# A change to a kernel

A Trainium2 kernel in raw Bass. Each change is traced through the code before it is run; then its result is given, and at the end why.

## The inputs

From the reference program:

~~~python
kernel_name = 'mk_sandwich_d2_jaxref_r8_a6d8a6'
~~~

The reference program's inputs, by name, type and shape:

~~~text
L0_attn_x: float32 [2, 512, 512]
L0_attn_wq: float32 [512, 512]
L0_attn_wk: float32 [512, 512]
L0_attn_wv: float32 [512, 512]
L0_attn_wo: float32 [512, 512]
L0_ffn_gate_w: float32 [1376, 512]
L0_ffn_up_w: float32 [1376, 512]
L0_ffn_down_w: float32 [512, 1376]
L0_ffn_gate_a: float32 [16, 512]
L0_ffn_gate_b: float32 [1376, 16]
L0_ffn_up_a: float32 [16, 512]
L0_ffn_up_b: float32 [1376, 16]
L0_ffn_down_a: float32 [16, 1376]
L0_ffn_down_b: float32 [512, 16]
L1_attn_Win: float32 [64, 512]
L1_attn_bin: float32 [64]
L1_attn_ln1_w: float32 [4, 64]
L1_attn_ln1_b: float32 [4, 64]
L1_attn_phz_re: float32 [4, 64]
L1_attn_phz_im: float32 [4, 64]
L1_attn_lc_re: float32 [4, 64]
L1_attn_lc_im: float32 [4, 64]
L1_attn_sc_lin: float32 [4, 64]
L1_attn_ln2_w: float32 [4, 64]
L1_attn_ln2_b: float32 [4, 64]
L1_attn_W1: float32 [4, 256, 64]
L1_attn_b1: float32 [4, 256]
L1_attn_W2: float32 [4, 64, 256]
L1_attn_b2: float32 [4, 64]
L1_attn_lnl_w: float32 [64]
L1_attn_lnl_b: float32 [64]
L1_attn_Wout: float32 [512, 64]
L1_attn_bout: float32 [512]
L1_ffn_w1: int32 [5504, 64]
L1_ffn_s1: float32 [11008]
L1_ffn_w2: int32 [5504, 64]
L1_ffn_s2: float32 [11008]
L1_ffn_w3: int32 [5504, 64]
L1_ffn_s3: float32 [11008]
~~~

## The kernel

This version passes the check below. Parts that the changes do not touch are left out, as marked.

~~~python
from collections import defaultdict
from contextlib import ExitStack
import concourse.bass as bass
from concourse import mybir
F32 = mybir.dt.float32
F32R = mybir.dt.float32r
BF16 = mybir.dt.bfloat16
I32 = mybir.dt.int32
ALU = mybir.AluOpType
ACT = mybir.ActivationFunctionType
AX_X = mybir.AxisListType.X
P = 128
B, S, D = 2, 512, 512
N = B * S
NT = N // P
TB = S // P
KD = D // P
H, HD = 32, 16
NPAIR = H // 2
F = 1376
HT = [(k * P, min(P, F - k * P)) for k in range((F + P - 1) // P)]
GROUPS = [(0, 4), (4, 8), (8, 11)]
RING = 5
STAGED = 6
CHUNKS = ((0, 4, 1, 5), (2, 6, 3, 7))
ORD = CHUNKS[0] + CHUNKS[1]
PROBS = 6
RANK = 16
GROUP4 = 64
C = 64
DEPTH, DFF = 4, 256
EPS = 1e-5
HALF = S // 2
TURN_LOW, TURN_HIGH = 32, 16
def sandwich(nc, a, out):
    es = ExitStack()
    sems = {}
    def sem(name):
        if name not in sems:
            sems[name] = es.enter_context(nc.semaphore(name))
        return sems[name]
    def sb(ctx, name, shape, dt=F32):
        return ctx.enter_context(nc.sbuf_tensor(name, shape, dt))
    with es:
# ... lines 45 to 48 left out
        xt_hi = sb(es, "xt_hi", [P, KD, N], F32R)
        xt_lo = sb(es, "xt_lo", [P, KD, N], F32R)
# ... lines 51 to 57 left out
        neghalf = sb(es, "neghalf", [P, 4])
        bnst = sb(es, "bnst", [P, 6])
        mv = sb(es, "mv", [P, 8, NT, 2])
        ve = sb(es, "ve", [P, 8, NT])
        rstd = sb(es, "rstd", [P, 8, NT])
        xn = sb(es, "xn", [P, 2, D])
        shifts = sb(es, "shifts", [P, 5, 2], I32)
        low_rows = sb(es, "low_rows", [P, 3])
# ... lines 66 to 69 left out
            w_hi = sb(at, "w_hi", [P, 3, KD, D], F32R)
            w_lo = sb(at, "w_lo", [P, 3, KD, D], F32R)
# ... lines 72 to 89 left out
                o_lo = sb(sub, "o_lo", [P, 2, KD, P], F32R)
        ff = ExitStack()
        with ff:
# ... lines 93 to 97 left out
            carry = sb(ff, "carry", [P, 4, DEPTH])
            negmean, shift_x, off = (sb(ff, name, [P, NT]) for name in ("negmean", "shift_x", "off"))
            off_tmp = sb(ff, "off_tmp", [P, 3, NT])
# ... lines 101 to 106 left out
            lora_x = sb(ff, "lora_x", [P, 2, D], F32R)
            lora_x_hi = sb(ff, "lora_x_hi", [P, D], F32R)
            turns = sb(ff, "turns", [P, DEPTH, 2, HALF])
            wd_hi = sb(ff, "wd_hi", [P, RING, D], F32R)
            wd_lo = sb(ff, "wd_lo", [P, RING, D], F32R)
            h_hi = sb(ff, "h_hi", [P, RING, D], F32R)
# ... lines 113 to 116 left out
            h_lo = sb(ff, "h_lo", [P, RING, D], F32R)
# ... lines 118 to 123 left out
            with ExitStack() as mx:
                g1 = sb(mx, "g1", [P, 2, B, HALF])
                ht, hb, hn, active, cos_in, sin_in, cos_out, sin_out = (
                    sb(mx, name, [P, HALF]) for name in ("ht", "hb", "hn", "active", "cos_in", "sin_in", "cos_out", "sin_out"))
                dscl = sb(mx, "dscl", [P, DEPTH, P])
# ... lines 129 to 136 stand in the diff
                b1 = sb(mx, "b1", [P, DEPTH, 2])
                last = sb(mx, "last", [P, 2])
                mbn = sb(mx, "mbn", [P, 4, 6])
# ... lines 140 to 149 stand in the diff
        ONE, TWO, TURN, FLIP, PV, PLACE, STACK, ALSO = range(8)
        FIRST_WO = [tau for tau in range(NT) if ORD[tau] < TB]
        THEN_WO = [tau for tau in range(NT) if ORD[tau] >= TB]
# ... lines 153 to 158 left out
        for m in range(-1, NQ + 1):
# ... lines 160 to 162 left out
            todo = [(TURN, int(m < 0), 0), (TURN, int(m < 0), 1), (STACK, stack, 0), (TWO, now_a, 0), (ONE, next_a, 3), (PLACE, now_b, 0),
# ... lines 164 to 170 left out
            if m == NQ - 1:
                todo = [(TWO, now_a, 0), (PLACE, now_b, 0), (TWO, now_a, 1), *first_wo(0, 0), (PV, m - 1, 3), (TWO, now_b, 0), *first_wo(0, 1),
# ... lines 173 to 181 left out
        RINGED = [e for e in PERIODS if e[0] in (ONE, TWO, FLIP)]
        nth = {}
        for what in (ONE, TWO, FLIP):
# ... lines 185 to 195 left out
        COMBOS = ((0, 0), (0, 1), (1, 0))
# ... lines 197 to 235 left out
        NM = len(HT)
        STEPS = [(s, ch, m) for s in (1, 3) for ch in range(2) for m in range(NM)]
        PRODUCTS = [(s, ch, m, g) for s, ch, m in STEPS for g in range(2)]
        TILES = [(s, ch, m, c) for s, ch, m in STEPS for c in range(3)]
# ... lines 240 to 252 left out
        plan, todo = {}, {}
        def put(engine, us, *event, after=(), rank=1, lag=0.15):
            plan[event] = (engine, us, after, rank, lag)
        def xn_free(s, tau):
# ... lines 257 to 262 stand in the diff
            if s == 2:
                return []
            if tau % TB >= 2:
                return [("xt_mix", 1, tau - 1)]
# ... lines 267 to 283 stand in the diff
            else:
# ... lines 285 to 314 stand in the diff
                    put("DVE", 0.3, "affine", ch, n + 1, k, after=(("h_turn", ch, n + 1, k),), rank=0)
# ... lines 316 to 329 stand in the diff
        def wout_bank_free(tau):
            return {1: [("gate", tau // TB, 2 * DEPTH - 1, 1, 1)], 3: [("xt_lo", 2, tau - 3)]}.get(tau % TB, [])
        last_main = [None]
        def main(us, *event, after=()):
            put("PE", us, *event, after=[*after, last_main[0]], rank=2, lag=0.0)
            last_main[0] = event
# ... lines 336 to 338 left out
        def weights(s, ch, m):
            n = STEPS.index((s, ch, m))
            for c in range(3):
                w = TILES.index((s, ch, m, c))
                free = [("w_lo",) + TILES[w - STAGED]] + [("d_keep", TILES[w - STAGED][2])] * (TILES[w - STAGED][3] == 2) if w >= STAGED else []
                put("SP", 0.6, "w_in", s, ch, m, c, after=free + ([("q_keep", m, c)] if s == 3 else []), lag=6.0 if s == 1 else 9.0)
                ready = ("w_in", s, ch, m, c)
                if c == 2 and s == 1 and ch == 0:
# ... lines 347 to 349 left out
                    ready = ("merge", m)
                if c < 2:
                    free = [("gate_up",) + STEPS[n - 2] + (c, 2)] if n >= 2 else []
# ... lines 353 to 372 stand in the diff
            for n, (j, m) in enumerate(order):
                tau = TB * ch + j
                start = []
                if (j, m) == next(e for e in order if e[0] == j):
                    before = ("part", s, tau - 2) if gq == 0 else ("sum", s, tau - 2) if gq == 1 else ("y_full", s, tau - 2)
                    if j < 2:
                        before = (EVICT[(gq - 1) % 3], s if gq or ch else 1, (TB * ch if gq else TB * ch - TB) + j + 2)
                        if gq == 0 and ch == 0 and s == 3:
                            before = ("y_full", 1, TB + j + 2)
# ... lines 382 to 390 left out
        def wo_product(n):
            tau = THEN_WO[n]
# ... lines 393 to 399 stand in the diff
            for m in range(NM):
                weights(s, ch, m)
# ... lines 402 to 407 left out
            for j in range(TB):
                boundary(s, TB * ch + j, ("y_full", s, TB * ch + j))
        for i in range(3):
# ... lines 411 to 423 stand in the diff
                wo_product(n - 1)
        wo_product(len(THEN_WO) - 1)
        for tau in range(NT):
            boundary(0, tau, ("y_wo", tau))
        for i in range(3):
# ... lines 429 to 437 stand in the diff
                put("DVE", 1.4, which, k, after=((which, k - 1), ("p_abs",) if which == "p_low" else ("p_low", 4)), rank=3)
        for l in range(DEPTH):
            for k in range(2):
# ... lines 441 to 458 stand in the diff
        FLOW, ends = [], {}
        idle = dict.fromkeys(("PE", "ACT", "DVE", "POOL", "SP"), 0.0)
        users = defaultdict(list)
        missing = {}
        for nth_put, (e, (engine, us, deps, rank, lag)) in enumerate(plan.items()):
            deps = {d for d in deps if d in plan}
            missing[e] = len(deps)
# ... lines 466 to 474 stand in the diff
            idle[engine] = begin + us
            ends[e] = begin + us
# ... lines 477 to 489 left out
        def after(engine, e, *producer):
            assert order_of[producer] < order_of[e], (e, producer)
            engine.wait_ge(sem(producer[0]), counted[producer])
# ... lines 493 to 499 left out
        def wout_bank(tau):
            return bank[(5, 6, 7, 5)[tau % TB]]
# ... lines 502 to 509 left out
        def by_batch(tile, k):
            return tile[:, steps_of(k)].rearrange("p (b c) -> p b c", b=B)
# ... lines 512 to 521 left out
        def _(sp):
# ... lines 523 to 541 left out
                    sp.dma_start(RAW[2], a["wo"].rearrange("(k p) n -> p k n", p=P)).then_inc(sem("wo_in"), 16)
# ... lines 543 to 545 left out
            def flow_step(e):
# ... lines 547 to 575 left out
                elif what == "q_in":
# ... lines 577 to 585 left out
                    else:
                        rows = slice(HT[m][0], HT[m][0] + n)
# ... lines 588 to 597 left out
                    else:
                        dst, src = full2[m, 0:n], src[0:n]
                    sp.dma_start(dst, src).then_inc(sem(f"quant_out{q % 2}"), 16)
# ... lines 601 to 607 stand in the diff
                elif what == "out":
                    t = ORD[i[0]]
                    after(sp, e, "x_sum", 3, i[0])
# ... lines 611 to 621 left out
        def _(pool):
            pool_steps = [0]
            def link(ins):
                pool_steps[0] += 1
                ins.then_inc(sem("pool_step"), 1)
                pool.wait_ge(sem("pool_step"), pool_steps[0])
# ... lines 628 to 664 left out
            def flow_step(e):
# ... lines 666 to 676 left out
                elif what == "w_lo":
# ... lines 678 to 685 left out
                    nc.gpsimd.tensor_tensor(lo, src, hi.bitcast(F32), ALU.subtract).then_inc(sem("w_lo"), 1)
                elif what == "h_lo":
                    s, ch, m = i
                    n, r = hid(m), STEPS.index((s, ch, m))
# ... lines 690 to 701 stand in the diff
                    steps = steps_of(i[2])
                    nc.gpsimd.tensor_tensor(sin_in[:, steps], active[:, steps], turns[:, i[1] // 2, 1, steps], ALU.mult).then_inc(sem("sin_in"), 1)
                elif what == "cos_out":
                    after(pool, e, "cos_scan", *i)
                    steps = steps_of(i[2])
                    nc.gpsimd.tensor_tensor(cos_in[:, steps], cos_out[:, steps], turns[:, i[1] // 2, 0, steps], ALU.mult).then_inc(sem("cos_out"), 1)
                elif what == "h_bias":
                    ch, n, k = i
                    after(pool, e, "h_conv", ch, n - 1, k)
                    nc.gpsimd.tensor_tensor(by_batch(hb, k), by_batch(ht, k), b2b[:, n // 2, :].unsqueeze(1).to_broadcast([P, B, C]), ALU.add).then_inc(sem("h_bias"), 1)
# ... lines 712 to 726 left out
        def _(act):
# ... lines 728 to 760 left out
            def flow_step(e):
# ... lines 762 to 770 left out
                elif what == "y_wo":
                    tau = i[0]
                    after(act, e, "wo", tau)
                    nc.scalar.activation(y[:, ORD[tau], :], wo_bank(tau), ACT.Copy).then_inc(sem("y_wo"), 1)
                elif what == "xn":
# ... lines 776 to 778 left out
                    if s == 0:
                        after(act, e, "wo", FIRST_WO[-1])
                    if s or tau >= 2:
# ... lines 782 to 787 stand in the diff
                    nc.scalar.activation(xt_hi[:, :, tau * P:(tau + 1) * P], xt_bank(s, tau).rearrange("p (k n) -> p k n", k=KD),
                                         ACT.Copy).then_inc(sem("xt_hi"), 1)
                elif what == "xt_mix":
# ... lines 791 to 794 left out
                    nc.scalar.activation(xt_mix[:, tau % 2, :, :], xt_bank(s, tau).rearrange("p (k n) -> p k n", k=KD),
                                         ACT.Copy).then_inc(sem("xt_mix"), 1)
# ... lines 797 to 802 left out
                    nc.scalar.activation(lora_x_hi[:, :], bank[5][:, :], ACT.Copy).then_inc(sem("lora_xh"), 1)
                elif what == "decay":
                    after(act, e, "p_abs")
                    nc.scalar.activation(pw[:, 3, :], pw[:, 2, :], ACT.Tanh).then_inc(sem("decay"), 1)
# ... lines 807 to 817 left out
                                             ACT.Copy).then_inc(sem("w_hi"), 1)
# ... lines 819 to 823 left out
                        nc.scalar.activation(wd_hi[0:n, r % RING, :], src[0:n], ACT.Copy).then_inc(sem("w_hi"), 1)
# ... lines 825 to 830 left out
                    nc.scalar.activation(sg[0:n, r % 2, :], bank[2 * r % 3][0:n, :], ACT.Silu).then_inc(sem("silu"), 1)
# ... lines 832 to 837 left out
                    nc.scalar.activation(h_hi[0:n, r % RING, :], hf[0:n, r % 2, :], ACT.Copy).then_inc(sem("h_hi"), 1)
# ... lines 839 to 841 left out
                    nc.scalar.activation(y[:, ORD[tau], :], bank[3 + tau % 2][:, :], ACT.Copy).then_inc(sem("part"), 1)
# ... lines 843 to 846 left out
                                         scale=chan[:, 0, n // 2:n // 2 + 1]).then_inc(sem("active"), 1)
# ... lines 848 to 851 left out
                                         bias=b1[:, n // 2, f:f + 1]).then_inc(sem("gate"), 1)
# ... lines 853 to 884 left out
        def _(dve):
            dve_steps = [0]
            def link(ins):
                dve_steps[0] += 1
                ins.then_inc(sem("dve_step"), 1)
                dve.wait_ge(sem("dve_step"), dve_steps[0])
# ... lines 891 to 931 left out
            def flow_step(e):
# ... lines 933 to 937 left out
                                            o_tile(tau, 0).bitcast(F32), ALU.subtract).then_inc(sem("o_lo"), 1)
# ... lines 939 to 960 left out
                elif what == "x_sum":
# ... lines 962 to 965 left out
                    if s < 3:
                        nc.vector.scalar_tensor_tensor(out=x[:, t, :], in0=src, scalar=rstd[:, n, tau:tau + 1], in1=x[:, t, :],
                                                       op0=ALU.mult, op1=ALU.add).then_inc(sem("x_sum"), 1)
                    else:
                        after(dve, e, "offsets", tau // TB)
                        link(nc.vector.scalar_tensor_tensor(out=off[:, tau:tau + 1], in0=mv[:, n, tau, 0:1], scalar=rstd[:, n, tau:tau + 1],
# ... lines 972 to 986 stand in the diff
                    nc.vector.tensor_tensor(xt_lo[:, :, tau * P:(tau + 1) * P], xt_bank(s, tau).rearrange("p (k n) -> p k n", k=KD),
                                            xt_hi[:, :, tau * P:(tau + 1) * P].bitcast(F32), ALU.subtract).then_inc(sem("xt_lo"), 1)
# ... lines 989 to 1000 left out
                    ins.then_inc(sem("side_lo"), 1)
                elif what == "lora_x":
# ... lines 1003 to 1006 left out
                    for g in range(2):
                        rows = slice(64 * g, 64 * g + 64)
                        ins = nc.vector.scalar_tensor_tensor(out=lora_x[rows, g, :], in0=lora_x_hi[rows, :].bitcast(F32), scalar=low_rows[rows, 1:2],
                                                             in1=bank[5][rows, :], op0=ALU.mult, op1=ALU.add)
                    ins.then_inc(sem("lora_x"), 1)
# ... lines 1012 to 1016 left out
                    nc.vector.tensor_tensor(raw[0:n, w % STAGED, :], raw[0:n, w % STAGED, :], bank[5][0:n, :], ALU.add).then_inc(sem("merge"), 1)
# ... lines 1018 to 1024 left out
                    nc.vector.tensor_tensor(hf[0:n, r % 2, :], sg[0:n, r % 2, :], bank[(2 * r + 1) % 3][0:n, :], ALU.mult).then_inc(sem("full"), 1)
# ... lines 1026 to 1034 left out
                                            ALU.add).then_inc(sem("sum" if what == "sum" else "y_full"), 1)
# ... lines 1036 to 1047 left out
                    ins.then_inc(sem("q_shift"), 1)
# ... lines 1049 to 1057 left out
                    nc.vector.tensor_tensor(w, w.bitcast(I32), scale, ALU.mult).then_inc(sem("q_scale"), 1)
                elif what == "p_sq":
                    dve.wait_ge(sem("chan_in"), 16)
# ... lines 1061 to 1065 left out
                    nc.vector.tensor_tensor(pw[:, 0, :], pw[:, 5, :], pw[:, 7, :], ALU.add).then_inc(sem("p_sq"), 1)
# ... lines 1067 to 1071 left out
                    nc.vector.tensor_tensor(pw[:, 2, :], pw[:, 5, :], pw[:, 1, :], ALU.mult).then_inc(sem("p_abs"), 1)
                    dve.wait_ge(sem("p_abs"), 1)
# ... lines 1074 to 1081 left out
                elif what == "turns":
# ... lines 1083 to 1092 left out
                    ins.then_inc(sem("turns"), 1)
                    dve.wait_ge(sem("turns"), counted[e])
                elif what == "scales":
                    dve.wait_ge(sem("chan_in"), 16)
                    after(dve, e, "side_lo", 2)
# ... lines 1098 to 1103 stand in the diff
                    dve.wait_ge(sem("mixer_in"), 160)
                    after(dve, e, "win", TB * ch + 2 * k + 1)
                    nc.vector.tensor_tensor(by_batch(ht, k), by_batch(bank[6], k), binb[:, :].unsqueeze(1).to_broadcast([P, B, C]),
                                            ALU.add).then_inc(sem("h_zero"), 1)
                elif what == "h_stats":
                    ch, n, k = i
                    after(dve, e, *(("h_zero", ch, k) if n == 0 else ("h_conv" if n % 2 else "h_mlp", ch, n - 1, k)))
                    for j in range(B * k, B * k + B):
                        ins = nc.vector.bn_stats(mbn[:, j, :], ht[:, j * C:(j + 1) * C])
                    link(ins)
# ... lines 1114 to 1130 stand in the diff
                    nc.vector.tensor_tensor(cos_in[:, steps], active[:, steps], turns[:, i[1] // 2, 0, steps], ALU.mult).then_inc(sem("cos_in"), 1)
                elif what in ("cos_scan", "sin_scan"):
# ... lines 1133 to 1147 left out
                                            ALU.mult).then_inc(sem("sin_out"), 1)
# ... lines 1149 to 1168 left out
                    nc.vector.tensor_scalar(active[:, steps_of(k)], turn_cols(k), w, bias, ALU.mult, ALU.add).then_inc(sem("affine"), 1)
# ... lines 1170 to 1216 left out
        def _(pe):
# ... lines 1218 to 1280 left out
            def flow_step(e):
# ... lines 1282 to 1300 left out
                    ins.then_inc(sem("o_turn"), 1)
# ... lines 1302 to 1311 left out
                                  lambda i, k: W[i][:, 0, k, :], range(KD)).then_inc(sem("wo"), 1)
# ... lines 1313 to 1319 left out
                    ins.then_inc(sem("xt"), 1)
                elif what == "win":
# ... lines 1322 to 1324 left out
                        pe.wait_ge(sem("mixer_in"), 160)
# ... lines 1326 to 1332 left out
                    ins.then_inc(sem("win"), 1)
                elif what == "lora_xa":
# ... lines 1335 to 1341 stand in the diff
                                  lambda i, k: XT[i][:, k, ch * 512:ch * 512 + 512], range(KD)).then_inc(sem("lora_xa"), 1)
                elif what == "merged":
                    m, n = i[0], hid(i[0])
# ... lines 1345 to 1349 left out
                    nc.tensor.matmul(bank[5][0:n, :], side_d[:, HT[m][0]:HT[m][0] + n], side_d[:, F:F + D], start=True, stop=True).then_inc(sem("merged"), 1)
                elif what == "gate_up":
                    s, ch, m, g, part = i
                    n, r = hid(m), STEPS.index((s, ch, m))
                    q = 2 * r + g
# ... lines 1355 to 1361 stand in the diff
                            after(pe, e, "y_wo", THEN_WO[-1])
                    if s == 1 and m == 0 and g == 0 and part == 2:
# ... lines 1364 to 1371 left out
                    ins.then_inc(sem("gate_up"), 1)
# ... lines 1373 to 1391 left out
                    ins.then_inc(sem("down"), 1)
# ... lines 1393 to 1395 left out
                    nc.tensor.transpose(turn_cols(k), hn[:, steps_of(k)], ident[:, :]).then_inc(sem("h_turn"), 1)
# ... lines 1397 to 1403 left out
                    nc.tensor.matmul(back_cols(k), sin_in[:, steps_of(k)], dscl[:, n // 2, :], start=False, stop=True).then_inc(sem("h_back"), 1)
                elif what == "up":
# ... lines 1406 to 1409 left out
                    for f in range(2):
                        for b in range(B):
                            rows = slice(C * b, C * b + C)
                            ins = nc.tensor.matmul(bank[5 + k + b][:, up_cols(k, f)], w1t[rows, n // 2, f * P:(f + 1) * P],
                                                   active[rows, steps_of(k)], start=True, stop=True)
                    ins.then_inc(sem("up"), 1)
                elif what == "h_down":
# ... lines 1417 to 1422 left out
                    ins.then_inc(sem("h_down"), 1)
                elif what == "wout":
                    tau = i[0]
# ... lines 1426 to 1435 stand in the diff
                    flow_step(g)
                elif what == TURN:
                    pe.wait_ge(sem("block_split"), 1 if g == 1 else halves)
# ... lines 1439 to 1487 left out
def kernel(**inputs):
# ... lines 1489 to 1493 left out
    A = {k: np.asarray(w) for k, w in inputs.items()}
    f32 = np.float32
    arr = {}
# ... lines 1497 to 1499 left out
        arr[n] = A["L0_attn_" + n][perm]
# ... lines 1501 to 1505 left out
        arr[name] = np.concatenate([halves, halves], 0).astype(ml_dtypes.bfloat16)
# ... lines 1507 to 1511 left out
    scale = 1.0 / np.sqrt(f32(HD))
    arr["rope_c"] = np.stack([c2 * scale, c2], 1).astype(f32)
    arr["rope_s"] = np.stack([s2 * scale, s2], 1).astype(f32)
    row = np.arange(P)
# ... lines 1516 to 1532 left out
    side = np.zeros((P, F + D), f32)
# ... lines 1534 to 1541 left out
        return np.concatenate([w, w], axis=1).reshape(rows, cols)
    arr["w13"] = np.stack([tiles(bytes_of(A["L1_ffn_" + n], F, D)) for n in ("w1", "w3")], 1)
    arr["w2"] = bytes_of(A["L1_ffn_w2"], D, F).T[:, perm]
    scales = []
# ... lines 1546 to 1555 left out
    arr["shifts"] = sh
    arr["win_t"] = A["L1_attn_Win"][:, perm].T.reshape(KD, P, C).transpose(1, 0, 2)
    w1 = A["L1_attn_W1"].transpose(2, 0, 1)
# ... lines 1559 to 1567 stand in the diff
    ch = np.stack([A["L1_attn_" + n].T for n in names], 1)
    arr["chan"] = np.concatenate([ch, ch], 0)
    arr["b1"] = A["L1_attn_b1"].reshape(DEPTH, 2, P).transpose(2, 0, 1)
# ... lines 1571 to 1584 left out
~~~

## The check

Each version is built for the chip and then run in the instruction-level simulator with its race detector on. The run must end, and the outputs must be finite and agree with the reference within bounds. A version can fail by a data race, a semaphore race, a deadlock, NaN or inf, wrong values, a read of memory that it has not written, or a refusal by the build. The simulator fills memory that was never written with NaN and refuses most reads of bytes that still belong to an earlier tile.

## Change 1, to the kernel above

~~~diff
--- before.py
+++ after.py
@@ -129,8 +129,8 @@
                 w1t = sb(mx, "w1t", [P, DEPTH, DFF])
                 w2t = sb(mx, "w2t", [P, DEPTH, 2, C])
                 wout = sb(mx, "wout", [P, D])
-                bout = sb(mx, "bout", [P, D])
-                first_row = sb(mx, "first_row", [P, P])
+                bout = sb(mx, "bout", [P, D], F32R)
+                one_rows = sb(mx, "one_rows", [P, P], F32R)
                 win = sb(mx, "win", [P, KD, C])
                 binb = sb(mx, "binb", [P, C])
                 b2b = sb(mx, "b2b", [P, DEPTH, C])
@@ -140,10 +140,16 @@
                 mmv = sb(mx, "mmv", [P, 4, 2])
                 var_eps = sb(mx, "var_eps", [P, 4])
                 inv_dev = sb(mx, "inv_dev", [P, 4])
+                less_mean = sb(mx, "less_mean", [P, 4])
+                shift_h = sb(mx, "shift_h", [P, 4])
             with ExitStack() as mx:
                 xt_mix = sb(mx, "xt_mix", [P, 2, KD, P])
+            with ExitStack() as bias:
+                sb(bias, "before_bias", [P, 1792])
+                bout_raw = sb(bias, "bout_raw", [P, D])
+                one_raw = sb(bias, "one_raw", [P, P])
             with ExitStack() as stage:
-                sb(stage, "before_stage", [P, 6912])
+                sb(stage, "before_stage", [P, 6936])
                 stage_w = sb(stage, "stage_w", [P, 2, D])
                 stage_s = sb(stage, "stage_s", [P, 2, D])
         block = es.enter_context(nc.Block())
@@ -257,6 +263,8 @@
             if tau % TB >= 2 or s == 0:
                 return ("xt", s, tau - 2)
             return ("xt", *((0, NT - 1), (2, TB - 1), (1, TB - 1), (1, NT - 1))[2 * s - 2 + tau // TB])
+        def turned_tiles(s, ch):
+            return [("xt_lo", s, TB * ch + j) for j in range(TB)]
         def xt_bank_free(s, tau):
             if s == 0:
                 return [("xt_lo", 0, tau - 2)] if tau >= 2 else []
@@ -267,17 +275,17 @@
             return [("xt_lo", 2, j) for j in range(TB)] if tau >= TB else [("xt_lo", 0, NT - 2), ("merge", NM - 1), ("lora_x", 1)] if tau == 0 else [("xt_lo", 0, NT - 1)]
         def boundary(s, tau, ready):
             ch, rank = tau // TB, int(s < 2)
-            put("DVE", 0.9, "y_stats", s, tau, after=(ready,), rank=rank)
-            put("POOL", 1.0, "y_rstd", s, tau, after=(("y_stats", s, tau),), rank=0)
-            put("DVE", 0.75 if s < 3 else 1.5, "x_sum", s, tau, after=(("y_rstd", s, tau),), rank=rank)
+            put("DVE", 1.0, "y_stats", s, tau, after=(ready,), rank=rank)
+            put("POOL", 0.9, "y_rstd", s, tau, after=(("y_stats", s, tau),), rank=0)
+            put("DVE", 0.78 if s < 3 else 1.8, "x_sum", s, tau, after=(("y_rstd", s, tau),), rank=rank)
             if s < 3:
-                put("DVE", 1.15, "x_stats", s, tau, after=(("x_sum", s, tau),), rank=rank)
+                put("DVE", 1.25, "x_stats", s, tau, after=(("x_sum", s, tau),), rank=rank)
                 put("POOL", 1.3, "x_rstd", s, tau, after=(("x_stats", s, tau),), rank=0)
-                put("ACT", 0.65, "xn", s, tau, after=(("x_rstd", s, tau), xn_free(s, tau), *([("wo", FIRST_WO[-1])] if s == 0 else [])))
-                put("PE", 1.0, "xt", s, tau, after=(("xn", s, tau), *xt_bank_free(s, tau)), rank=0)
+                put("ACT", 0.82, "xn", s, tau, after=(("x_rstd", s, tau), xn_free(s, tau), *([("wo", FIRST_WO[-1])] if s == 0 else [])))
+                put("PE", 0.7, "xt", s, tau, after=(("xn", s, tau), *xt_bank_free(s, tau)), rank=0)
                 if s == 1:
                     put("ACT", 0.65, "xt_mix", s, tau, after=(("xt", s, tau), ("win", tau - 2)), rank=0)
-                    put("PE", 0.9, "win", tau, after=(("xt_mix", s, tau), ("merge", NM - 1), ("lora_x", 1), *([("h_zero", ch, 0)] if tau % TB == 2 else [])), rank=0)
+                    put("PE", 1.05, "win", tau, after=(("xt_mix", s, tau), ("merge", NM - 1), ("lora_x", 1), *([("h_zero", ch, 0)] if tau % TB == 2 else [])), rank=0)
                 else:
                     put("ACT", 0.65, "xt_hi", s, tau, after=(("xt", s, tau),), rank=0)
                     put("DVE", 0.7, "xt_lo", s, tau, after=(("xt_hi", s, tau),), rank=rank)
@@ -285,30 +293,29 @@
                 put("SP", 0.5, "out", tau, after=(("x_sum", s, tau),))
         def norm(ch, n, k):
             source = (("h_zero", ch, k) if n == 0 else ("h_conv", ch, n - 1, k) if n % 2 else ("h_mlp", ch, n - 1, k))
-            put("DVE", 1.3, "h_stats", ch, n, k, after=(source,), rank=0)
+            put("DVE", 1.25, "h_stats", ch, n, k, after=(source,), rank=0)
             put("POOL", 1.15, "h_rstd", ch, n, k, after=(("h_stats", ch, n, k),), rank=0)
-            put("DVE", 0.28, "h_centre", ch, n, k, after=(("h_stats", ch, n, k),), rank=0)
-            put("DVE", 0.6, "h_norm", ch, n, k, after=(("h_rstd", ch, n, k), ("h_centre", ch, n, k)), rank=0)
+            put("ACT", 0.65, "h_norm", ch, n, k, after=(("h_rstd", ch, n, k),), rank=0)
             put("PE", 0.3, "h_turn", ch, n, k, after=(("h_norm", ch, n, k),), rank=0)
         def mixer(ch):
             for k in range(2):
-                put("DVE", 0.3, "h_zero", ch, k, after=[("win", TB * ch + 2 * k + b) for b in range(B)] + [("mixer_in",), ("turns", DEPTH - 1, 1)], rank=0)
+                put("DVE", 0.3, "h_zero", ch, k, after=[("win", TB * ch + 2 * k + b) for b in range(B)] + [("mixer_in",), ("bout_lo",), ("turns", DEPTH - 1, 1)], rank=0)
             for l in range(DEPTH):
                 n = 2 * l
                 for k in range(2):
                     norm(ch, n, k)
-                    put("ACT", 0.4, "active", ch, n, k, after=(("h_turn", ch, n, k),), rank=0)
+                    put("ACT", 0.47, "active", ch, n, k, after=(("h_turn", ch, n, k),), rank=0)
                     put("DVE", 0.4, "cos_in", ch, n, k, after=(("active", ch, n, k), ("turns", l, 1)), rank=0)
                     put("POOL", 0.6, "sin_in", ch, n, k, after=(("active", ch, n, k), ("turns", l, 1)), rank=0)
                     before = [("cos_scan", ch, n, 0), ("sin_scan", ch, n, 0), ("carry", n - 2)] if k else [("carry", n)] if ch else [("decay",)]
-                    put("DVE", 0.45, "cos_scan", ch, n, k, after=[("cos_in", ch, n, k)] + before, rank=0)
-                    put("DVE", 0.45, "sin_scan", ch, n, k, after=(("sin_in", ch, n, k), ("cos_scan", ch, n, k)), rank=0)
+                    put("DVE", 0.7, "cos_scan", ch, n, k, after=[("cos_in", ch, n, k)] + before, rank=0)
+                    put("DVE", 0.7, "sin_scan", ch, n, k, after=(("sin_in", ch, n, k), ("cos_scan", ch, n, k)), rank=0)
                     put("POOL", 0.6, "cos_out", ch, n, k, after=(("cos_scan", ch, n, k),), rank=0)
-                    put("DVE", 0.6, "sin_out", ch, n, k, after=(("sin_scan", ch, n, k),), rank=0)
-                    put("PE", 0.55, "h_back", ch, n, k, after=(("cos_out", ch, n, k), ("sin_out", ch, n, k), ("scales",)), rank=0)
+                    put("DVE", 0.45, "sin_out", ch, n, k, after=(("sin_scan", ch, n, k),), rank=0)
+                    put("PE", 0.65, "h_back", ch, n, k, after=(("cos_out", ch, n, k), ("sin_out", ch, n, k), ("scales",)), rank=0)
                     put("DVE", 0.28, "h_conv", ch, n, k, after=(("h_back", ch, n, k),), rank=0)
                 if ch == 0:
-                    put("DVE", 0.5, "carry", n, after=(("sin_out", ch, n, 1),), rank=1)
+                    put("DVE", 1.4, "carry", n, after=(("sin_out", ch, n, 1),), rank=1)
                 for k in range(2):
                     norm(ch, n + 1, k)
                     put("POOL", 0.6, "h_bias", ch, n + 1, k, after=(("h_conv", ch, n, k),))
@@ -316,14 +323,14 @@
                     put("PE", 0.7, "up", ch, n + 1, k, after=(("affine", ch, n + 1, k), *up_bank_free(ch, n + 1, k)), rank=0)
                     for f in range(2):
                         put("ACT", 0.45, "gate", ch, n + 1, k, f, after=(("up", ch, n + 1, k),), rank=0)
-                    put("PE", 0.9, "h_down", ch, n + 1, k, after=(("gate", ch, n + 1, k, 1),), rank=0)
+                    put("PE", 1.0, "h_down", ch, n + 1, k, after=(("gate", ch, n + 1, k, 1),), rank=0)
                     put("DVE", 0.28, "h_mlp", ch, n + 1, k, after=(("h_down", ch, n + 1, k), ("h_bias", ch, n + 1, k)), rank=0)
             n = 2 * DEPTH
             for k in range(2):
                 norm(ch, n, k)
                 put("DVE", 0.3, "affine", ch, n, k, after=(("h_turn", ch, n, k),), rank=0)
             for tau in range(TB * ch, TB * ch + TB):
-                put("PE", 1.0, "wout", tau, after=(("affine", ch, n, tau % TB // 2), *wout_bank_free(tau)), rank=0)
+                put("PE", 1.35, "wout", tau, after=(("bout_lo",), ("affine", ch, n, tau % TB // 2), *wout_bank_free(tau)), rank=0)
                 boundary(2, tau, ("wout", tau))
         def up_bank_free(ch, n, k):
             return [("gate", ch, n, 0, 1)] if k else [("gate", ch, n - 2, 1, 1)] if n > 2 else [("h_zero", ch, 1)]
@@ -353,20 +360,20 @@
                 else:
                     free = [last_down(*STEPS[n - RING])] if n >= RING else [("wo", THEN_WO[-1])]
                 put("ACT", 0.65, "w_hi", s, ch, m, c, after=free + [ready], rank=2)
-                put("POOL", 1.3, "w_lo", s, ch, m, c, after=(("w_hi", s, ch, m, c),), rank=2)
+                put("POOL", 1.4, "w_lo", s, ch, m, c, after=(("w_hi", s, ch, m, c),), rank=2)
         def products(s, ch, m):
             n = STEPS.index((s, ch, m))
             for g in range(2):
                 q = 2 * n + g
                 free = [(("silu", "full")[(q - 3) % 2],) + PRODUCTS[q - 3][:3]] if q >= 3 else [("y_wo", THEN_WO[-1])]
                 for part in range(3):
-                    start = [("w_lo", s, ch, m, g), ("xt_lo", s - 1, TB * ch + TB - 1), *free] if part == 0 else []
+                    start = [("w_lo", s, ch, m, g), *turned_tiles(s - 1, ch), *free] if part == 0 else []
                     main(0.235 * len(parts_of(s, part)), "gate_up", s, ch, m, g, part, after=start + [("lora_x", ch)] * (s == 1 and part == 2))
                 if g == 0:
                     put("ACT", 0.62, "silu", s, ch, m, after=(("gate_up", s, ch, m, 0, 2), *([("full",) + STEPS[n - 2]] if n >= 2 else [])), rank=0, lag=0.2)
             put("DVE", 0.69, "full", s, ch, m, after=(("silu", s, ch, m), ("gate_up", s, ch, m, 1, 2), *([("h_lo",) + STEPS[n - 2]] if n >= 2 else [])), rank=0)
             put("ACT", 0.65, "h_hi", s, ch, m, after=(("full", s, ch, m), *([last_down(*STEPS[n - RING])] if n >= RING else [])), rank=0)
-            put("POOL", 1.35, "h_lo", s, ch, m, after=(("h_hi", s, ch, m),), rank=0)
+            put("POOL", 1.45, "h_lo", s, ch, m, after=(("h_hi", s, ch, m),), rank=0)
         EVICT = ("part", "sum", "y_full")
         def down(s, ch, gq):
             order = down_order(gq)
@@ -393,7 +400,7 @@
             main(2.9, "wo", tau, after=[("o_lo", tau)] + ([("y_wo", THEN_WO[n - 2])] if n >= 2 else []))
             put("ACT", 0.65, "y_wo", tau, after=(("wo", tau),), rank=0)
         def lora_tokens(ch):
-            main(2.9, "lora_xa", ch, after=(("side_lo", 0), ("side_lo", 1), ("xt_lo", 0, TB * ch + TB - 1), ("merge", NM - 1 if ch else -1)))
+            main(2.9, "lora_xa", ch, after=(("side_lo", 0), ("side_lo", 1), *turned_tiles(0, ch), ("merge", NM - 1 if ch else -1)))
             put("ACT", 0.65, "lora_xh", ch, after=(("lora_xa", ch),) + ((("gate_up", 1, 0, NM - 1, 1, 2),) if ch else ()), rank=0)
             put("DVE", 1.5, "lora_x", ch, after=(("lora_xh", ch),), rank=0)
         def ffn(s, ch):
@@ -411,13 +418,13 @@
             put("SP", 0.6, "side_in", i, lag=6.0)
         put("SP", 0.5, "chan_in", lag=4.0)
         for n, tau in enumerate(FIRST_WO):
-            put("PE", 1.1, "o_turn", tau, after=[("o_lo", FIRST_WO[n - 1])] if n else [])
+            put("PE", 0.65, "o_turn", tau, after=[("o_lo", FIRST_WO[n - 1])] if n else [])
             put("ACT", 0.65, "o_hi", tau, after=(("o_turn", tau),))
             put("DVE", 0.7, "o_lo", tau, after=(("o_hi", tau),))
             put("PE", 2.9, "wo", tau, after=[("o_lo", tau)] + ([("y_wo", FIRST_WO[n - 1])] if n else []))
             put("ACT", 0.65, "y_wo", tau, after=(("wo", tau),), rank=0)
         for n, tau in enumerate(THEN_WO):
-            main(1.1, "o_turn", tau, after=(("o_lo", THEN_WO[n - 2] if n >= 2 else FIRST_WO[-1]), ("y_wo", FIRST_WO[-1])))
+            main(0.65, "o_turn", tau, after=(("o_lo", THEN_WO[n - 2] if n >= 2 else FIRST_WO[-1]), ("y_wo", FIRST_WO[-1])))
             put("ACT", 0.65, "o_hi", tau, after=[("o_turn", tau)] + ([("wo", THEN_WO[n - 2])] if n >= 2 else []), rank=0)
             put("DVE", 0.7, "o_lo", tau, after=(("o_hi", tau),), rank=0)
             if n:
@@ -429,9 +436,9 @@
             put("ACT", 1.0 if i else 0.65, "side_hi", i, after=(("side_in", i),), rank=1)
             put("DVE", 2.2 if i else 0.7, "side_lo", i, after=(("side_hi", i),), rank=2)
         lora_tokens(0)
-        put("DVE", 0.9, "p_sq", after=(("chan_in",), ("full", 1, 0, 1)), rank=3)
+        put("DVE", 2.8, "p_sq", after=(("chan_in",), ("full", 1, 0, 1)), rank=3)
         put("POOL", 1.0, "p_inv", after=(("p_sq",),), rank=3)
-        put("DVE", 0.5, "p_abs", after=(("p_inv",),), rank=3)
+        put("DVE", 2.4, "p_abs", after=(("p_inv",),), rank=3)
         put("ACT", 2.8, "decay", after=(("p_abs",),), rank=3)
         for which, steps in (("p_low", 5), ("p_high", 4)):
             for k in range(steps):
@@ -441,18 +448,20 @@
                 put("DVE", 2.2, "turns", l, k, after=(("p_high", 3), ("side_lo", 2), ("wo", THEN_WO[-1]), ("turns", l, k - 1), ("full", 1, 0, 3 + l)), rank=3)
         for q, (m, c) in enumerate(QUANT):
             put("SP", 1.0, "q_in", m, c, after=[("q_keep",) + QUANT[q - 2]] if q >= 2 else [("wo", THEN_WO[-1])], lag=6.0)
-            put("DVE", 0.78 if c < 2 else 1.4, "q_shift", m, c, after=(("q_in", m, c),), rank=3)
+            put("DVE", 0.85 if c < 2 else 1.7, "q_shift", m, c, after=(("q_in", m, c),), rank=3)
             put("DVE", 1.0, "q_scale", m, c, after=(("q_shift", m, c),), rank=3, lag=1.0)
             put("SP", 0.6, "q_keep", m, c, after=(("q_scale", m, c),), lag=5.0)
         ffn(1, 0)
         put("SP", 4.5, "mixer_in", after=(("merged", NM - 1),), lag=4.0)
-        put("DVE", 1.0, "scales", after=(("side_lo", 2), ("p_sq",), ("full", 1, 0, 8)), rank=3)
+        put("ACT", 1.0, "bout_hi", after=(("mixer_in",),), rank=1)
+        put("DVE", 0.75, "bout_lo", after=(("bout_hi",),), rank=1)
+        put("DVE", 3.2, "scales", after=(("side_lo", 2), ("p_sq",), ("full", 1, 0, 8)), rank=3)
         mixer(0)
         ffn(1, 1)
         mixer(1)
         ffn(3, 0)
-        put("DVE", 0.5, "offsets", 0, after=[("y_rstd", 2, tau) for tau in range(TB)], rank=1)
-        put("DVE", 0.5, "offsets", 1, after=[("y_rstd", 2, tau) for tau in range(TB, NT)], rank=1)
+        put("POOL", 1.2, "offsets", 0, after=[("y_rstd", 2, tau) for tau in range(TB)], rank=1)
+        put("POOL", 1.2, "offsets", 1, after=[("y_rstd", 2, tau) for tau in range(TB, NT)], rank=1)
         ffn(3, 1)
         for e in EARLY:
             plan[e] = (plan[e][0], 0.0, [d for d in plan[e][2] if d in EARLY], -1, 0.0)
@@ -466,9 +475,37 @@
             todo[e] = [0.0, rank, nth_put]
             for d in deps:
                 users[d].append(e)
+        URGENT = {}
+        def part_of(what, *i):
+            if what in ("q_in", "q_shift", "q_scale", "q_keep"):
+                return "dequant", 0, 0
+            if what in ("w_in", "w_hi", "w_lo"):
+                return "weights", i[0], i[1]
+            if what in ("gate_first", "gate_up", "silu", "full", "h_hi", "h_lo", "down"):
+                return "ffn", i[0], i[1]
+            if what in ("y_stats", "y_rstd", "x_sum", "x_stats", "x_rstd", "xn", "xt", "xt_hi", "xt_mix", "xt_lo"):
+                return "boundary", i[0], i[1] // TB
+            if what in ("win", "wout"):
+                return "boundary", 1 + (what == "wout"), i[0] // TB
+            if what in ("part", "sum", "y_full"):
+                return "evict", 0, 0
+            if what in ("merged", "merge", "d_keep", "lora_xa", "lora_xh", "lora_x"):
+                return "lora", 0, 0
+            if what == "carry" or what[0:2] == "p_" or what in ("bout_hi", "bout_lo", "turns", "scales", "decay", "offsets", "out", "mixer_in") or not i or what[0:4] == "side" or what[-2:] == "wo" or what[0:2] == "o_":
+                return "other", 0, 0
+            return "mixer", i[0], 0
+        to_end, unplaced = {}, {e: len(users[e]) for e in plan}
+        last_ones = [e for e in plan if not unplaced[e]]
+        while last_ones:
+            e = last_ones.pop()
+            to_end[e] = plan[e][1] + max((plan[e][4] + to_end[f] for f in users[e]), default=0.0)
+            for d in {d for d in plan[e][2] if d in plan}:
+                unplaced[d] -= 1
+                if not unplaced[d]:
+                    last_ones.append(d)
         ready = [e for e in plan if not missing[e]]
         while ready:
-            e = min(ready, key=lambda e: (max(todo[e][0], idle[plan[e][0]]), todo[e][1], todo[e][2]))
+            e = min(ready, key=lambda e: (max(todo[e][0], idle[plan[e][0]]), min(todo[e][1], 0), -to_end[e] - URGENT.get(part_of(*e), 0), todo[e][2]))
             ready.remove(e)
             engine, us, deps, rank, lag = plan[e]
             begin = max(todo[e][0], idle[engine])
@@ -601,7 +638,7 @@
                 elif what == "mixer_in":
                     after(sp, e, "merged", NM - 1)
                     for dst, name in ((win[:, :, :], "win_t"), (w1t[:, :, :], "w1_t"), (w2t[:, :, :, :], "w2_t"), (wout[:, :], "wout_t"),
-                                      (bout[:, :], "bout"), (first_row[:, :], "first_row"), (b1[:, :, :], "b1"), (last[:, :], "last")):
+                                      (bout_raw[:, :], "bout"), (one_raw[:, :], "one_rows"), (b1[:, :, :], "b1"), (last[:, :], "last")):
                         sp.dma_start(dst, a[name]).then_inc(sem("mixer_in"), 16)
                     sp.dma_start(binb[:, :], a["bin"].partition_broadcast(P)).then_inc(sem("mixer_in"), 16)
                     sp.dma_start(b2b[:, :, :].rearrange("p l c -> p (l c)"), a["b2"].partition_broadcast(P)).then_inc(sem("mixer_in"), 16)
@@ -690,12 +727,23 @@
                     after(pool, e, "h_hi", s, ch, m)
                     nc.gpsimd.tensor_tensor(h_lo[0:n, r % RING, :], hf[0:n, r % 2, :], h_hi[0:n, r % RING, :].bitcast(F32),
                                             ALU.subtract).then_inc(sem("h_lo"), 1)
+                elif what == "offsets":
+                    cols = slice(TB * i[0], TB * i[0] + TB)
+                    after(pool, e, "y_rstd", 2, TB * i[0] + TB - 1)
+                    terms = [off_tmp[:, k, cols] for k in range(3)]
+                    for k in range(3):
+                        ins = nc.gpsimd.tensor_tensor(terms[k], mv[:, 2 * k + 1, cols, 0], rstd[:, 2 * k + 1, cols], ALU.mult)
+                    link(ins)
+                    link(nc.gpsimd.tensor_tensor(off[:, cols], terms[0], terms[1], ALU.add))
+                    nc.gpsimd.tensor_tensor(off[:, cols], off[:, cols], terms[2], ALU.add).then_inc(sem("offsets"), 1)
                 elif what == "p_inv":
                     after(pool, e, "p_sq")
                     nc.gpsimd.tensor_tensor(pw[:, 1, :], pw[:, 0, :], neghalf[:, 0:4], ALU.pow).then_inc(sem("p_inv"), 1)
                 elif what == "h_rstd":
                     after(pool, e, "h_stats", *i)
-                    nc.gpsimd.tensor_tensor(inv_dev[:, B * i[2]:B * i[2] + B], var_eps[:, B * i[2]:B * i[2] + B], neghalf[:, 0:B], ALU.pow).then_inc(sem("h_rstd"), 1)
+                    both = slice(B * i[2], B * i[2] + B)
+                    link(nc.gpsimd.tensor_tensor(inv_dev[:, both], var_eps[:, both], neghalf[:, 0:B], ALU.pow))
+                    nc.gpsimd.tensor_tensor(shift_h[:, both], less_mean[:, both], inv_dev[:, both], ALU.mult).then_inc(sem("h_rstd"), 1)
                 elif what == "sin_in":
                     after(pool, e, "active", *i)
                     after(pool, e, "turns", i[1] // 2, 1)
@@ -782,6 +830,17 @@
                         after(act, e, *xn_free(s, tau))
                     nc.scalar.activation(xn[:, tau % 2, :], x[:, ORD[tau], :], ACT.Identity, bias=shift_x[:, tau:tau + 1],
                                          scale=rstd[:, n, tau:tau + 1]).then_inc(sem("xn"), 1)
+                elif what == "h_norm":
+                    k = i[2]
+                    after(act, e, "h_rstd", *i)
+                    for j in range(B * k, B * k + B):
+                        ins = nc.scalar.activation(hn[:, j * C:(j + 1) * C], ht[:, j * C:(j + 1) * C], ACT.Identity, bias=shift_h[:, j:j + 1],
+                                                   scale=inv_dev[:, j:j + 1])
+                    ins.then_inc(sem("h_norm"), 1)
+                elif what == "bout_hi":
+                    act.wait_ge(sem("mixer_in"), 160)
+                    nc.scalar.activation(one_rows[:, :], one_raw[:, :], ACT.Copy)
+                    nc.scalar.activation(bout[:, :], bout_raw[:, :], ACT.Copy).then_inc(sem("bout_hi"), 1)
                 elif what == "xt_hi":
                     s, tau = i
                     after(act, e, "xt", s, tau)
@@ -972,15 +1031,6 @@
                                                             in1=off[:, tau:tau + 1], op0=ALU.mult, op1=ALU.add))
                         link(nc.vector.tensor_scalar(y[:, t, :], y[:, t, :], rstd[:, n, tau:tau + 1], off[:, tau:tau + 1], ALU.mult, ALU.subtract))
                         nc.vector.tensor_tensor(x[:, t, :], x[:, t, :], y[:, t, :], ALU.add).then_inc(sem("x_sum"), 1)
-                elif what == "offsets":
-                    cols = slice(TB * i[0], TB * i[0] + TB)
-                    after(dve, e, "y_rstd", 2, TB * i[0] + TB - 1)
-                    terms = [off_tmp[:, k, cols] for k in range(3)]
-                    for k in range(3):
-                        ins = nc.vector.tensor_tensor(terms[k], mv[:, 2 * k + 1, cols, 0], rstd[:, 2 * k + 1, cols], ALU.mult)
-                    link(ins)
-                    link(nc.vector.tensor_tensor(off[:, cols], terms[0], terms[1], ALU.add))
-                    nc.vector.tensor_tensor(off[:, cols], off[:, cols], terms[2], ALU.add).then_inc(sem("offsets"), 1)
                 elif what == "xt_lo":
                     s, tau = i
                     after(dve, e, "xt_hi", s, tau)
@@ -1098,6 +1148,10 @@
                     for l in range(DEPTH):
                         ins = nc.vector.tensor_scalar(dscl[:, l, :], ident[:, :], chan[:, 6, l:l + 1], None, ALU.mult)
                     ins.then_inc(sem("scales"), 1)
+                elif what == "bout_lo":
+                    after(dve, e, "bout_hi")
+                    nc.vector.scalar_tensor_tensor(out=bout[:, :], in0=bout[:, :].bitcast(F32), scalar=low_rows[:, 1:2],
+                                                   in1=bout_raw[:, :], op0=ALU.mult, op1=ALU.add).then_inc(sem("bout_lo"), 1)
                 elif what == "h_zero":
                     ch, k = i
                     after(dve, e, "turns", DEPTH - 1, 1)
@@ -1114,17 +1168,8 @@
                     for j in range(B * k, B * k + B):
                         ins = nc.vector.bn_aggr(mmv[:, j, :], mbn[:, j, :])
                     link(ins)
+                    nc.vector.tensor_scalar(less_mean[:, B * k:B * k + B], mmv[:, B * k:B * k + B, 0], -1.0, None, ALU.mult)
                     nc.vector.tensor_scalar(var_eps[:, B * k:B * k + B], mmv[:, B * k:B * k + B, 1], EPS, None, ALU.add).then_inc(sem("h_stats"), 1)
-                elif what == "h_centre":
-                    k = i[2]
-                    nc.vector.tensor_tensor(by_batch(hn, k), by_batch(ht, k), mmv[:, B * k:B * k + B, 0:1].to_broadcast([P, B, C]),
-                                            ALU.subtract).then_inc(sem("h_centre"), 1)
-                elif what == "h_norm":
-                    k = i[2]
-                    after(dve, e, "h_rstd", *i)
-                    after(dve, e, "h_centre", *i)
-                    nc.vector.tensor_tensor(by_batch(hn, k), by_batch(hn, k), inv_dev[:, B * k:B * k + B].unsqueeze(2).to_broadcast([P, B, C]),
-                                            ALU.mult).then_inc(sem("h_norm"), 1)
                 elif what == "cos_in":
                     steps = steps_of(i[2])
                     after(dve, e, "active", *i)
@@ -1335,7 +1380,8 @@
                     ch = i[0]
                     for k in range(2):
                         after(pe, e, "side_lo", k)
-                    after(pe, e, "xt_lo", 0, TB * ch + TB - 1)
+                    for tile in turned_tiles(0, ch):
+                        after(pe, e, *tile)
                     if ch:
                         after(pe, e, "merge", NM - 1)
                     split_product(bank[5][:, :], lambda i, k: (lora_a_hi, lora_a_lo)[i][:, k, :],
@@ -1355,7 +1401,8 @@
                     if part == 0:
                         after(pe, e, "w_lo", s, ch, m, g)
                         if m == 0 and g == 0:
-                            after(pe, e, "xt_lo", s - 1, TB * ch + TB - 1)
+                            for tile in turned_tiles(s - 1, ch):
+                                after(pe, e, *tile)
                         if q >= 3:
                             after(pe, e, ("silu", "full")[(q - 3) % 2], *PRODUCTS[q - 3][:3])
                         elif q == 0:
@@ -1426,10 +1473,11 @@
                     k, b = tau % TB // 2, tau % B
                     rows = slice(C * b, C * b + C)
                     after(pe, e, "affine", tau // TB, 2 * DEPTH, k)
+                    after(pe, e, "bout_lo")
                     for free in wout_bank_free(tau):
                         after(pe, e, *free)
                     nc.tensor.matmul(wout_bank(tau), active[rows, steps_of(k)], wout[rows, :], start=True, stop=False)
-                    nc.tensor.matmul(wout_bank(tau), first_row[rows, :], bout[rows, :], start=False, stop=True).then_inc(sem("wout"), 1)
+                    nc.tensor.matmul(wout_bank(tau), one_rows[rows, :], bout[rows, :], start=False, stop=True).then_inc(sem("wout"), 1)
             for e in PERIODS:
                 what, g, i = e
                 if what == ALSO:
@@ -1559,9 +1607,9 @@
     arr["w1_t"] = np.concatenate([w1, w1], 0)
     arr["w2_t"] = A["L1_attn_W2"].transpose(0, 2, 1).reshape(DEPTH, 2, P, C).transpose(2, 0, 1, 3)
     arr["wout_t"] = np.concatenate([A["L1_attn_Wout"].T[:, perm]] * 2, 0)
-    row_of = np.arange(P)[:, None] % C == 0
+    row_of = (row[:, None] % C == 0) | (row[:, None] % C == RANK)
     arr["bout"] = np.where(row_of, A["L1_attn_bout"][perm], np.float32(0))
-    arr["first_row"] = np.broadcast_to(row_of, (P, P)).astype(f32)
+    arr["one_rows"] = np.broadcast_to(row_of, (P, P)).astype(f32)
     arr["bin"] = A["L1_attn_bin"]
     arr["b2"] = A["L1_attn_b2"].reshape(DEPTH * C)
     names = ("ln1_w", "ln1_b", "phz_re", "phz_im", "lc_re", "lc_im", "sc_lin", "ln2_w", "ln2_b", "b2")
~~~

### Trace

1. Hunks in order.
   - `bout` and `first_row` become F32R `bout` and `one_rows`.
   - `less_mean` and `shift_h` are added, a `bias` stack holds `bout_raw` and `one_raw`, and `before_stage` goes from 6912 to 6936.
   - `turned_tiles` lists four `xt_lo` events.
   - Costs change. `h_centre` goes and `h_norm` moves to ACT. `h_zero` and `wout` gain a dependency on `bout_lo`.
   - `gate_up` and `lora_xa` depend on all four tiles.
   - `bout_hi` (ACT) and `bout_lo` (DVE) are new. `offsets` moves to POOL.
   - The scheduler key becomes longest path to the end.
   - Two DMAs of `mixer_in` go to the raw tiles.
   - POOL gets `offsets` and a second op in `h_rstd`. ACT gets `h_norm` and `bout_hi`. DVE loses three blocks and gains `bout_lo` and the `less_mean` op.
   - PE waits change, and the host arrays gain rows with index % 64 == 16.

2. Overlay offsets, in floats from the start of the mixer region. `g1` is 2*2*256 = 1024. Then come `ht` 1024-1280, `hb` 1280-1536, `hn` 1536-1792, `active` 1792-2048, `cos_in` 2048-2304 and `sin_in` 2304-2560. `bout_raw` starts at 1792 and covers `active` and `cos_in`. `one_raw`, 2304-2432, lies in `sin_in`. `xt_mix` is 1024 floats over `g1` only.

3. Does the stage still clear the mixer? To the end of `sin_out`: 3072. `dscl` 512, `w1t` 1024, `w2t` 512, `wout` 512, `bout` 512, `one_rows` 128, `win` 256, `binb` 64 and `b2b` 256 give 6848. `b1` gives 6856. If small tiles pad to 8 floats, `last` gives 6864, `mbn` 6888, `mmv` 6896, `var_eps` 6904 and `inv_dev` 6912, exactly the old constant. Two more give 6928, below 6936. The growth of 96 bytes is small, and the full total cannot be formed.

4. Who overwrites the raw tiles, and when? They are filled by `mixer_in`: eight list DMAs plus two are 10, so 160, the value in `act.wait_ge(sem("mixer_in"), 160)`. ACT reads both in `bout_hi`. DVE reads `bout_raw` in `bout_lo` after `after(dve, e, "bout_hi")`. The first `active` write follows `h_turn`, `h_norm`, `h_rstd`, `h_stats` and `h_zero`, and `h_zero` has `("bout_lo",)` in its plan, so `bout_lo` stands ahead of it on DVE. The Trainium skill states that VectorE is strict FIFO, and `link` in `h_stats` waits for a later DVE op. `cos_in` and `sin_in` come after `active`. The overwrite is ordered.

5. Can an earlier user of 1792-2432 collide with the DMA? The attention buffers are hidden, but the neighbouring `w1t` and `dscl` region was already loaded at this point. `turns` may use scratch: `h_zero` waits for `("turns", DEPTH - 1, 1)`, which suggests scratch among the mixer tiles. The lines of `turns` are left out. The offset 1792 skips `g1`, `ht`, `hb` and `hn`, and nothing printed puts scratch at or above it. This stays open without evidence of a fault.

6. Bias arithmetic. `bout_hi` rounds raw into `bout`, and `bout_lo` forms hi*mask + raw with `low_rows[:, 1:2]`. `lora_x` uses the same column and form, so a mask of 0 on high rows and -1 on low ones fits. Row 0 then holds rounded raw and row 16 holds raw minus hi. `one_rows` is 1 at rows 0, 16, 64 and 80, and each `wout` contracts 64 rows, so the bias enters as hi + lo once. Row 16 as a low row rests on hidden setup, though `RANK` = 16 agrees. Other rows are zero and stay zero.

7. Operand legality. The second `wout` matmul has both operands F32R, written by ACT and DVE through F32R tiles. The first keeps both F32. Both write fp32 partial sums to one bank, `start=True` then `start=False`, which adds where the written bits are set: 128 rows by 512 columns both times. `bout_lo` starts every operand at partition 0. `one_rows` is written just before `bout_hi`'s increment on ACT, a strict FIFO, and PE waits on `bout_lo`, which follows it.

8. `h_norm` on ACT. Inputs: `ht` is complete because `h_stats` linked on it. `less_mean` and `var_eps` are written in DVE order ahead of the increment. POOL links `inv_dev` before `shift_h`, then increments `h_rstd` once. The result is ht*inv_dev - mean*inv_dev, equal to the removed pair. The tile has 64 columns per j, and k=0 covers j 0,1 while k=1 covers j 2,3. `hn` reuse at n+1: `h_stats` follows `h_conv` or `h_mlp`, which follow PE's use of the turned data, so the last transpose is over. `shift_h` columns are per k and reused down the same chain.

9. Does `h_zero(1,k)` overwrite `ht` while ACT `h_norm(0,8,k)` reads it, now that the read is no longer on DVE? `h_zero(1,k)` waits for `win` 4+2k+1. That needs `xn(1, tau)`, and `xn_free` for s=1, ch=1 indexes entry 1 of the tuple, `(2, TB - 1)`, so `xt(2,3)` for tau 4 and 5. `xt(2,3)` follows `wout(3)`, which follows `affine(0,8,1)`, `h_turn` and `h_norm(0,8,1)`, with k=0 likewise earlier through `wout` 0 and 1 on PE. Later tiles chain through `xt(tau - 2)`. The path closes.

10. `offsets` on POOL. Its SBUF inputs `mv` were covered by earlier `y_rstd` waits on `y_stats`, `rstd` is POOL's own and is covered by its wait on `y_rstd`, and links separate the sums. GpSimd touches no PSUM here. DVE keeps `after(dve, e, "offsets", tau // TB)`, now cross-engine. The assert in `after` needs `offsets` placed before `x_sum(3, .)`, and the plan has no such dependency. With no users its `to_end` is 1.2, so it loses ties on POOL. The key's first field is still the begin time, so any idle gap on POOL takes it. Between `y_rstd(2,3)` and the first `y_rstd(3,0)` stands a whole eleven-step feed-forward, with POOL work of 1.4 and 1.45 units against longer PE work. A gap is very likely.

11. Reordering by the new key. The waits on the last `xt_lo` are replaced by all four, which removes the reliance on tile order. `h_zero` still waits only for `win` 2k+1 while reading 2k as well. If PE placed 2k+1 first, 2k would be unwaited. Readiness follows `y_full` order and ties fall to `nth_put`, so 2k should go first, but this is not proven. Every `after` asserts that its producer is earlier in one global order, so a built schedule cannot contain a cycle among these waits.

12. New scheduler code. `unplaced` starts at `len(users[e])`, `users` is filled once per member of a dependency set, and the reverse walk decrements over the same set, so every event gets a `to_end`. `URGENT` is empty, and `part_of` handles events without indices through `not i`.

13. Weighing. No certain fault appears. The riskiest new access is the reuse of `active` bytes for `bout_raw`, closed by `("bout_lo",)` in the plan of `h_zero`. Residual risks are hidden scratch in `turns`, and pairs ordered only by schedule, such as `win` and `offsets`. A pass is the forecast, with a data race as the nearest alternative.

Verdict before the run: it passes the check (chance of passing: 72 in 100).

### Result

The version failed with a data race.

~~~text
RaceCondition: Single-core race (core 0)
READ(g1) without proper synchronization with prior op WRITE(g1) which is Activation instruction #371, but this READ is only synchronized with Activation instructions through #370.
Prior Instruction I-3156 : ACT Activation wait:S[up]>=1 out=[dt.float32@g1_set:[[1024, 128], [256, 2], [1, 128]]] in=[dt.float32@psum_set+2816:[[4096, 128], [512, 2], [1, 128]], dt.float32@b1_set:[[8, 128], [1, 1]], 1, 0] func=ActivationFunctionType.Silu  update:S[gate]++1
Current Instruction I-9751 :  PE Matmult wait:S[gate]>=1 out=[dt.float32@psum_set+2688:[[4096, 128], [1, 64]]] in=[dt.float32@w2t_set:[[512, 128], [1, 64]], dt.float32@g1_set:[[1024, 128], [1, 128]]] start_tensor_calc=True stop_tensor_calc=False tile_size=(128, 128) tile_position=(0, 0) 
~~~

## Trying a fix

The message pairs an ACT write of `g1` with a PE read. Activation #371 takes `b1` at column 0, so it is the `gate` of `f` = 0. The PE Matmult is likely the `h_down` of that layer; it waits for `gate` >= 1, which covers ACT only through #370. The count 1 therefore belongs to the `f` = 1 gate, placed first.

In the plan `h_down` names only gate 1, and gate 0 has no user. The new key sorts ties by `-to_end`: gate 0 has 0.45, gate 1 carries the rest of the mixer. The old tie-break, `nth_put`, kept 0 before 1.

A repair can place gate 0 first. An edge from gate 0 to gate 1 does so for `h_down` and for the bank-free waits alike. The same reliance stands in `h_zero` on `win`, in `offsets` on `y_rstd`, in `turns` across layers and in `x_sum` on `offsets`.

~~~diff
--- before.py
+++ after.py
@@ -278,5 +278,5 @@
             put("DVE", 1.0, "y_stats", s, tau, after=(ready,), rank=rank)
             put("POOL", 0.9, "y_rstd", s, tau, after=(("y_stats", s, tau),), rank=0)
-            put("DVE", 0.78 if s < 3 else 1.8, "x_sum", s, tau, after=(("y_rstd", s, tau),), rank=rank)
+            put("DVE", 0.78 if s < 3 else 1.8, "x_sum", s, tau, after=(("y_rstd", s, tau), *([("offsets", ch)] if s == 3 else [])), rank=rank)
             if s < 3:
                 put("DVE", 1.25, "x_stats", s, tau, after=(("x_sum", s, tau),), rank=rank)
@@ -323,5 +323,5 @@
                     put("PE", 0.7, "up", ch, n + 1, k, after=(("affine", ch, n + 1, k), *up_bank_free(ch, n + 1, k)), rank=0)
                     for f in range(2):
-                        put("ACT", 0.45, "gate", ch, n + 1, k, f, after=(("up", ch, n + 1, k),), rank=0)
+                        put("ACT", 0.45, "gate", ch, n + 1, k, f, after=(("up", ch, n + 1, k), *([("gate", ch, n + 1, k, 0)] if f else [])), rank=0)
                     put("PE", 1.0, "h_down", ch, n + 1, k, after=(("gate", ch, n + 1, k, 1),), rank=0)
                     put("DVE", 0.28, "h_mlp", ch, n + 1, k, after=(("h_down", ch, n + 1, k), ("h_bias", ch, n + 1, k)), rank=0)
@@ -446,5 +446,5 @@
         for l in range(DEPTH):
             for k in range(2):
-                put("DVE", 2.2, "turns", l, k, after=(("p_high", 3), ("side_lo", 2), ("wo", THEN_WO[-1]), ("turns", l, k - 1), ("full", 1, 0, 3 + l)), rank=3)
+                put("DVE", 2.2, "turns", l, k, after=(("p_high", 3), ("side_lo", 2), ("wo", THEN_WO[-1]), ("turns", l - 1 + k, 1 - k), ("full", 1, 0, 3 + l)), rank=3)
         for q, (m, c) in enumerate(QUANT):
             put("SP", 1.0, "q_in", m, c, after=[("q_keep",) + QUANT[q - 2]] if q >= 2 else [("wo", THEN_WO[-1])], lag=6.0)
@@ -730,5 +730,6 @@
                 elif what == "offsets":
                     cols = slice(TB * i[0], TB * i[0] + TB)
-                    after(pool, e, "y_rstd", 2, TB * i[0] + TB - 1)
+                    for tau in range(TB * i[0], TB * i[0] + TB):
+                        after(pool, e, "y_rstd", 2, tau)
                     terms = [off_tmp[:, k, cols] for k in range(3)]
                     for k in range(3):
@@ -1157,5 +1158,6 @@
                     after(dve, e, "turns", DEPTH - 1, 1)
                     dve.wait_ge(sem("mixer_in"), 160)
-                    after(dve, e, "win", TB * ch + 2 * k + 1)
+                    for b in range(B):
+                        after(dve, e, "win", TB * ch + 2 * k + b)
                     nc.vector.tensor_tensor(by_batch(ht, k), by_batch(bank[6], k), binb[:, :].unsqueeze(1).to_broadcast([P, B, C]),
                                             ALU.add).then_inc(sem("h_zero"), 1)
~~~

With the edge, gate 1 is always placed after gate 0, so its count covers both writes of `g1` in ACT order, and every wait on gate 1 stays sound. No tile or semaphore is added, and each extra wait names a producer that the plan already puts earlier. The new edges close no cycle. The main risk is another pair in the left-out lines that was ordered only by the old tie-break, which this first race may have hidden. Chance of passing: 73 in 100.

The patched version passed the check.

The run confirms that the patched version passes; it was not run on a chip. The `gate` edge cures the fault and gives up the freedom to place gate 1 first. The other four hunks add order, and none was tested alone. "The same reliance" is false of `x_sum` on `offsets`: that wait names its own event and lacked only a plan edge. Still to check: `gate_up` names only `("y_wo", THEN_WO[-1])`, and the lines that give the banks of the earlier `wo` products are left out.

## Why change 1 failed

The rule comes from the code and the message: a wait for a count covers only the increments up to that count, so a wait for the last of a group covers its siblings only if they were placed before it. Before the change the key `(begin, rank, nth_put)` protected these lines, since f=0 was put first at an equal start. In the patched version gate 1's count covers both on ScalarE, whose queue the Trainium skill calls strict FIFO. A chip could be harmed by the failed version too (not run), since engines synchronise only through semaphores and the matmul could read stale `g1`.

The trace in hindsight. Step 11 went wrong. It took up the new key but tested only `win`, and claimed "ties fall to `nth_put`". In the key, `-to_end[e]` precedes `todo[e][2]`, so `nth_put` decides only when path lengths are equal as well. Step 10 had already noted that an event with no users gets a tiny `to_end`, but applied this to `offsets` alone.

The printed loop `for f in range(2)` with its unchanged `after`, beside the `h_down` line naming only gate 1, shows two equally ready ACT events with very unequal paths. That would have given the reversed order before the run. The assert that step 11 cited checks only the named producer, never its unnamed sibling.

Step 5 was also wrong about `dscl`, which is not loaded at all: `scales` computes it on DVE. Step 13 had a data race as the nearest alternative, but named `win` and `offsets`, neither of which is the reported pair. The patched version orders both more tightly, and no run shows that either was at fault.

To carry over. When a list scheduler's tie-break changes from issue order to path length, list each group of sibling events of which consumers wait for only the last. Where both could start at the same time, a sibling with a shorter path is placed behind it unless an explicit dependency orders the pair. Either add that dependency, or make the consumers depend on and wait for every member of the group.
